# A change to a kernel

A Trainium2 kernel in raw Bass. Each change is traced through the code before it is run; then its result is given, and at the end why.

## The inputs

From the reference program:

~~~python
kernel_name = 'mk_flamingo_gated_d1_seqx_r4_f5d648'
~~~

The reference program's inputs, by name, type and shape:

~~~text
x: float32 [4, 512, 256]
ctx_2048: float32 [4, 512, 512]
g_xattn: float32 [1]
g_ffn: float32 [1]
L0_xattn_w_qkv: float32 [768, 256]
L0_xattn_w_proj: float32 [256, 256]
L0_xattn_b_proj: float32 [256]
L0_ffn_router_w: float32 [256, 8]
L0_ffn_w1: float32 [8, 256, 1024]
L0_ffn_w2: float32 [8, 1024, 256]
L0_ffn_bias: float32 [1, 1, 256]
~~~

## The kernel

This version passes the check below. Parts that the changes do not touch are left out, as marked.

~~~python
from contextlib import ExitStack
import concourse.bass as bass
from concourse import mybir
ALU = mybir.AluOpType
ACT = mybir.ActivationFunctionType
F32 = mybir.dt.float32
F32R = mybir.dt.float32r
BF16 = mybir.dt.bfloat16
U32 = mybir.dt.uint32
I32 = mybir.dt.int32
AX_X = mybir.AxisListType.X
P = 128
B, T, C = 4, 512, 256
H, D = 16, 16
TC = 512
NKEY = TC + T
KT = NKEY // P
QT = T // P
G, HG = 4, 4
NGROUP = B * G
E, F, TOPK = 8, 1024, 2
NTOK = B * T
CAP = NTOK // E
SLOTS = TOPK * CAP
NSLOT = E * SLOTS
ROW = C + TOPK + 1
NPART = 3
PAIRS = [(0, 0), (0, 1), (0, 2), (1, 0), (1, 1), (2, 0)]
KROWS = len(PAIRS) * D
AROWS = KROWS + NPART
EPS = 1e-5
ROOT_SEED = 1597463007.0
NEWTON = 3
NORM_LINKS = 6 + 3 * NEWTON
NOBODY = 1 << 20
DROPPED = 1 << 16
SLOTS_PER_GROUP = 16
STEPS = NGROUP * SLOTS_PER_GROUP
# ... lines 39 to 44 stand in the diff
    behind = 1 <= g <= NGROUP
    if behind and s == 1:
        yield "copy_out", g - 1
    if c < STEPS:
        yield "scores", c
    if 2 <= c <= STEPS and s % 2 == 0:
# ... lines 51 to 69 left out
class Tally:
    def __init__(self):
        self.n, self.reg, self.per = 0, None, 0
    def step(self, m=1):
        self.n += m
    def at(self, d=0):
        return self.n + d if self.reg is None else self.reg * self.per + (self.n + d)
    def begin(self, reg, per):
        self.reg, self.per, self.n0 = reg, per, self.n
    def end(self, turns):
        assert self.n - self.n0 == self.per, (self.n - self.n0, self.per)
        self.n, self.reg = self.n0 + self.per * turns, None
def build(nc, x_in, ctx_kT, ctx_v, g_x, g_f, w_qkvT, w_projT, b_proj, router_w, w1, w2, bias, out):
# ... lines 83 to 87 left out
    def sem(name):
        return stack.enter_context(nc.semaphore(name))
    with stack:
        ident = sb("ident", [P, P], F32)
# ... lines 92 to 96 left out
        gates = sb("gates", [P, 2], F32)
        tanh_g = sb("tanh_g", [P, 2], F32)
        b_row = sb("b_row", [P, C], F32)
        bias_row = sb("bias_row", [P, C], F32)
        x_sb = sb("x_sb", [P, B * QT, C], F32)
# ... lines 102 to 108 left out
        held = sb("held", [P, 2], F32)
        root_t = sb("root_t", [P, QT], F32)
        k6 = sb("k6", [P, H, NKEY], BF16, phase1)
        q6 = sb("q6", [P, H, T], BF16, phase1)
        v_stash = sb("v_stash", [P, 2, B, QT, C], F32, phase1)
        v_ones = sb("v_ones", [P, KT, H, 2 * D], F32, phase1)
# ... lines 115 to 117 left out
        w_p = sb("w_p", [P, 2, C], F32, phase1)
        w_r = sb("w_r", [P, 2, E], F32, phase1)
# ... lines 120 to 124 left out
        neg_parts = sb("neg_parts", [SLOTS_PER_GROUP, NPART, P], BF16, phase1)
# ... lines 126 to 140 left out
        parts = sb("parts", [P, NPART, 4, T], BF16, phase1)
        c_parts = sb("c_parts", [P, NPART, 2, T], BF16, phase1)
        empty = sb("empty", [P, ROW], F32, phase1)
        with ExitStack() as early:
            xn = sb("xn", [P, QT, C], F32, early)
            xnT = sb("xnT", [P, 2, T], F32, early)
            w_qkv = sb("w_qkv", [P, 2, 3 * C], F32, early)
            qk = sb("qk", [P, 4, T], F32, early)
            ctxk = sb("ctxk", [P, 2, T], F32, early)
# ... lines 150 to 159 left out
        w2_p.append([sb(f"w2_{h}1", [P, F // P, C], F32R, phase2) for h in ("hi", "lo")])
        hid = sb("hid", [P, 4, SLOTS], F32, phase2)
        hid_p = [sb(f"hid_{h}", [P, F // P, SLOTS], F32R, phase2) for h in ("hi", "lo")]
        y_sb = [sb(f"y_sb{i}", [P, SLOTS // P, C], F32, phase2) for i in range(2)]
        phase2.close()
        ps = stack.enter_context(nc.psum_tensor("ps", [P, 8, 512], F32))
        q_dram = nc.dram_tensor("q_parts", (B, NPART, C, T), BF16, kind="Internal").ap()
# ... lines 167 to 172 stand in the diff
        consts_done, empty_done, empty_out = sem("consts_done"), sem("empty_done"), sem("empty_out")
        xn_done, xnT_ready, xnT_done = sem("xn_done"), sem("xnT_ready"), sem("xnT_done")
        qkv_ready, qkv_out = sem("qkv_ready"), sem("qkv_out")
        parts_done, cparts_done = sem("parts_done"), sem("cparts_done")
        parts_out, cparts_out = sem("parts_stored"), sem("cparts_stored")
        xb_done = sem("xb_done")
        one_row, k_ones = sem("one_row"), sem("k_ones")
        qk_in = [sem(f"qk_loaded{g}") for g in range(G)]
        shift_in = [sem(f"shift_in{g}") for g in range(G)]
        s_ready, max_done = sem("max_scores_ready"), sem("max_done")
        st_ready, exp_done = sem("scores_ready"), sem("exp_done")
        pv_done, o_copied = sem("pv_done"), sem("o_copied")
        v_set = sem("v_set")
        misc_ready, misc_free = sem("misc_ready"), sem("misc_free")
        shift_done = sem("shift_parts_done")
        x1_done, xd_done = sem("x1_done"), sem("xd_done")
        lexp_done, hot_done, slot_done = sem("lexp_done"), sem("hot_done"), sem("slot_done")
        res_done, res_out, scattered = sem("residual_done"), sem("residual_stored"), sem("scattered")
        w_raw_in = [sem(f"w_raw_in{i}") for i in range(2)]
        xe_in = [sem(f"xe_in{i}") for i in range(2)]
        xeT_ready, xeT_done = sem("xeT_ready"), sem("xeT_done")
        w_hi, w1_lo, w2_lo = sem("w_hi"), sem("w1_lo"), sem("w2_lo")
        h_ready, h_out, hid_done = sem("h_ready"), sem("h_out"), sem("hid_done")
        hhi_done, y_ready, y_done = sem("hhi_done"), sem("y_ready"), sem("y_done")
        tok_done, added, rows_added = sem("tok_done"), sem("added"), sem("rows_added")
        xd_free = sem("xd_free")
        def bank(i, n=1):
            return ps[:, i, :] if n == 1 else ps[:, i:i + n, :]
# ... lines 201 to 203 left out
        MISC = bank(7)
        SPE = SLOTS // P
        FT = F // P
        def run_steps(eng, steps, tallies, turn=TURN):
            steps(0, turn)
            with eng.Fori(0, B - 1) as i:
                for t, per in tallies:
                    t.begin(i, per)
                steps(turn, turn + PERIOD, i)
                for t, per in tallies:
                    t.end(B - 1)
            steps(turn + PERIOD * (B - 1), STEPS + PERIOD)
# ... lines 216 to 249 stand in the diff
                sp.dma_start(w2_raw[k][:, :, :], w2[bass.ds(e, 1)].rearrange("a (k p) c -> p (a k) c", p=P)) \
                    .then_inc(w_raw_in[k], 16)
            def load_rows(e, k):
                sp.dma_start(xe[k][:, :, :], slot_dram[bass.ds(e * SLOTS, SLOTS), :]
                             .rearrange("(s p) c -> p s c", p=P)).then_inc(xe_in[k], 16)
            def load_group(b, g):
                for r, (pq, pk) in enumerate(PAIRS):
                    sp.dma_start(q6[r * D:(r + 1) * D, HG * g:HG * (g + 1), :],
                                 q_dram[bass.ds(b, 1), pq, HG * D * g:HG * D * (g + 1), :]
                                 .rearrange("a (h d) t -> d (a h) t", d=D)).then_inc(qk_in[g], 16)
# ... lines 260 to 282 stand in the diff
                        if what == "scores":
                            st.step(2)
                        elif what == "load":
# ... lines 286 to 293 stand in the diff
            sp.wait_ge(pv_done, NGROUP * KT)
            sp.wait_ge(scattered, B * QT * TOPK * 16)
            load_rows(0, 0)
            load_rows(1, 1)
            def reload(n, k):
# ... lines 299 to 301 left out
                sp.wait_ge(y_done, (n + 1) * SPE + 2)
# ... lines 303 to 308 left out
        def _(pool):
            link_n = Tally()
            def link(ins):
                ins.then_inc(chain_p, 1)
                link_n.step()
                pool.wait_ge(chain_p, link_n.at())
# ... lines 315 to 319 left out
            def copy(dst, src):
                names = {2: "p (a) -> p a", 3: "p (a b) -> p a b", 4: "p (a b c) -> p a b c"}[len(src.shape)]
                units = {k: 1 for k in "abc"[:len(src.shape) - 2]}
# ... lines 323 to 327 left out
            pool.sem_inc(cparts_out, 3 * 16)
            pool.sem_inc(xd_free, 1)
            pool.sem_inc(rows_added, 2)
            link(pool.memset(held_p[:, 9:10], 1.0))
            link(pool.memset(ident[:, :], 0.0))
            pool.affine_select(out=ident[:, :], in_=ident[:, :], compare_op=ALU.not_equal, fill=1.0, base=0,
                               pattern=[[-1, P]], channel_multiplier=1).then_inc(consts_done, 1)
# ... lines 335 to 344 left out
            link(pool.memset(empty[:, :], 0.0))
            pool.memset(empty[:, C + TOPK:ROW], float(NOBODY)).then_inc(empty_done, 1)
            def batch(b):
                pool.wait_ge(ctxk_in, (b + 1) * 16)
                pool.wait_ge(cparts_out, (b + 1) * (3 * 16))
                link(copy(c_parts[:, 0], ctxk[:, :, :]))
                link(pool.tensor_tensor(ctxk[:, :, :], ctxk[:, :, :], c_parts[:, 0], ALU.subtract))
# ... lines 352 to 365 stand in the diff
                    ins = copy(
                        v_ones[:, half * QT:(half + 1) * QT, HG * g:HG * (g + 1), 0:D],
# ... lines 368 to 375 stand in the diff
                link(pool.tensor_tensor(neg_m[:, :], neg_m[:, :], neg_parts[:, 0, :], ALU.subtract))
# ... lines 377 to 390 stand in the diff
                    pool.tensor_tensor(lo, raw, hi, ALU.subtract).then_inc(w1_lo, 1)
            def steps(c0, c1, i=0):
                for c in range(c0, c1):
                    for what, n in steps_at(c):
                        if what in SHARED:
                            turn.step()
                        if what == "norm2" and c >= STEPS:
                            cut_w1(0, 0)
                        if what == "values":
                            pv.step()
                        elif what == "set_v":
                            pool.wait_ge(pv_done, pv.at(-1 - 2 * KT))
                            set_v(i + n // G, n % G)
                        elif what == "turn_max":
                            pool.wait_ge(shift_in[(n - 1) % G], (i + ((n - 1) // G + 1)) * (16 * NPART))
# ... lines 406 to 412 stand in the diff
                                for k in range(TOPK):
                                    pool.indirect_dma_start(
                                        out=slot_dram, out_offset=bass.IndirectOffsetOnAxis(
                                            ap=slot_u[:, t, k:k + 1], axis=0),
                                        in_=xd[:, t, :], in_offset=None,
                                        bounds_check=NSLOT - 1, oob_is_err=False).then_inc(scattered, 16)
                            pool.wait_ge(xd_done, rt.at())
                            rows = x_sb[:, bass.ds(i * QT + n * QT, QT), :]
                            pool.tensor_tensor(rows, rows, spread(bias_row, QT), ALU.add).then_inc(res_done, 1)
                            pool.wait_ge(res_done, rt.at())
# ... lines 423 to 425 left out
                            pool.wait_ge(scattered, rt.at() * (QT * TOPK * 16))
                            touch(2).then_inc(xd_free, 1)
            run_steps(pool, steps, [(pv, G * KT), (turn, TURNS), (rt, 1), (link_n, 3 * G + 2)])
            def add_rows(n, k):
                pool.wait_ge(tok_done, n + 1)
                link(touch(8))
                for s in range(SPE):
                    pool.wait_ge(y_done, n * SPE + (s + 3))
# ... lines 434 to 440 left out
            pool.wait_ge(res_out, B * 16)
            with pool.Fori(0, (E - 2) // 2) as j:
# ... lines 443 to 446 left out
                add_rows(j * 2 + 1, 1)
                link_n.end((E - 2) // 2)
            cut_w1(E - 1, 1)
            add_rows(E - 2, 0)
            add_rows(E - 1, 1)
# ... lines 452 to 474 stand in the diff
                act.wait_ge(misc_ready, turn.at())
                return act.activation(dst, src, ACT.Copy, scale=scale).then_inc(misc_free, 1)
            def cut_high(n, k):
                act.wait_ge(w_raw_in[k], (n - k) * 16 + 32)
                for raw, part in ((w1_raw, w1_p), (w2_raw, w2_p)):
                    for hi, src in zip(pieces(part[k][0]), pieces(raw[k])):
                        act.activation(hi, src, ACT.Copy).then_inc(w_hi, 1)
# ... lines 482 to 487 stand in the diff
                        if what == "scores":
                            kt, pair = c % SLOTS_PER_GROUP // 2, c % 2
                            buf = pexp[kt % NP]
                            if pair == 0:
                                kt_n.step()
                                if c >= 2 * NP:
                                    act.wait_ge(pv_done, kt_n.at(-NP))
                            for j in range(2):
                                st.step()
                                act.wait_ge(st_ready, st.at())
                                act.activation(buf[:, 2 * pair + j, :], bank(4 + j), ACT.Exp).then_inc(exp_done, 1)
                        elif what == "copy_out":
                            oc.step()
                            act.wait_ge(pv_done, oc.at() * KT)
                            act.wait_ge(misc_ready, turn.at())
                            act.activation(o_t[:, :], bank(6), ACT.Copy).then_inc(o_copied, 1)
                        elif what == "turn_max":
                            act.wait_ge(shift_done, tmax.at())
# ... lines 506 to 509 left out
                            evict(x1T[:, int(what[-1]), :])
                        elif what in SHARED:
                            turn.step()
                        elif what == "top2":
                            rt.step()
                            act.wait_ge(misc_free, turn.at())
# ... lines 516 to 523 stand in the diff
                for f in range(FT):
                    act.wait_ge(h_ready, n * FT + (f + 1))
                    act.wait_ge(hid_done, n * FT + (f + 1))
                    act.activation(hid[:, f % 4, :], bank(2 + f % 4), ACT.Gelu_apprx_tanh).then_inc(h_out, 1)
                    act.wait_ge(h_out, n * FT + (f + 5))
                    act.activation(hid_p[0][:, f, :], hid[:, f % 4, :], ACT.Copy).then_inc(hhi_done, 1)
# ... lines 530 to 538 left out
        def _(dve):
            link_n = Tally()
            def link(ins):
                ins.then_inc(chain_v, 1)
                link_n.step()
                dve.wait_ge(chain_v, link_n.at())
            def hold():
                dve.tensor_copy(held[:, 0:1], held[:, 1:2]).then_inc(chain_v, 1)
# ... lines 547 to 549 left out
            def layer_norm(dst, b, done):
                hold()
                for t in range(QT):
                    ins = dve.bn_stats(stats[:, t, :], x_row(b, t))
                link(ins)
                hold()
                for t in range(QT):
                    ins = dve.bn_aggr(meanvar[:, t, :], stats[:, t, :])
                link(ins)
                link(dve.tensor_scalar(var[:, :], meanvar[:, :, 1], EPS, None, ALU.add))
                link(dve.tensor_scalar(rstd[:, :].bitcast(I32), var[:, :].bitcast(I32), -0.5, ROOT_SEED,
                                       ALU.mult, ALU.add))
                for _ in range(NEWTON):
                    link(dve.scalar_tensor_tensor(out=root_t[:, :], in0=rstd[:, :], scalar=-0.5, in1=rstd[:, :],
                                                  op0=ALU.mult, op1=ALU.mult))
                    link(dve.tensor_tensor(root_t[:, :], root_t[:, :], var[:, :], ALU.mult))
                    link(dve.scalar_tensor_tensor(out=rstd[:, :], in0=root_t[:, :], scalar=1.5, in1=rstd[:, :],
                                                  op0=ALU.add, op1=ALU.mult))
                for t in range(QT):
# ... lines 569 to 595 stand in the diff
                dve.wait_ge(s_ready, unit.at())
# ... lines 597 to 602 stand in the diff
            def per_row(x, n, shape):
                return x.rearrange("p (q o) -> p q o", o=1).to_broadcast(shape)
            def steps(c0, c1, i=0):
                for c in range(c0, c1):
                    for what, n in steps_at(c):
                        if what == "max":
                            row_max(n)
# ... lines 610 to 637 left out
                        elif what == "top2":
# ... lines 639 to 652 left out
                            for k in range(TOPK):
                                ins = dve.tensor_tensor(
# ... lines 655 to 659 left out
                            dve.tensor_copy(xd[:, :, C + TOPK:ROW].rearrange("p q o -> p (q o)"),
                                            token_no[:, bass.ds((i + n) * QT, QT)]).then_inc(xd_done, 1)
                        elif what == "ranks":
# ... lines 663 to 671 left out
                            dve.wait_ge(misc_free, turn.at())
# ... lines 673 to 678 left out
                        elif what in SHARED:
                            turn.step()
                        if what == "x1_t1" and c >= STEPS:
                            cut_w2(0, 0, 0)
                            cut_w2(0, 0, 1)
            def cut_w2(n, k, j):
# ... lines 685 to 692 stand in the diff
            def cut_rows(n, k):
                for c in range(2):
                    dve.wait_ge(xeT_ready, n * 2 + (c + 1))
                    link(dve.tensor_copy(xeT[0][:, c, :], bank(c)))
                    dve.tensor_tensor(xeT[1][:, c, :], bank(c), xeT[0][:, c, :], ALU.subtract).then_inc(xeT_done, 1)
                dve.wait_ge(rows_added, n + 1)
                dve.tensor_copy(tok_u[k][:, :], xe[k][:, :, ROW - 1]).then_inc(tok_done, 1)
            def results(n, k):
                for s in range(SPE):
                    dve.wait_ge(y_ready, n * SPE + (s + 1))
                    w = C + s * P // CAP
                    dve.tensor_scalar(y_sb[k][:, s, :], bank(6 + s % 2)[:, 0:C], xe[k][:, s, w:w + 1], None,
                                      ALU.mult).then_inc(y_done, 1)
            def hidden(n, k, first=False):
                for f in range(FT):
                    dve.wait_ge(hhi_done, n * FT + (f + 1))
                    dve.tensor_tensor(hid_p[1][:, f, :], hid[:, f % 4, :], hid_p[0][:, f, :], ALU.subtract) \
                        .then_inc(hid_done, 1)
# ... lines 711 to 718 left out
            with dve.Fori(0, (E - 2) // 2) as j:
                link_n.begin(j, 4)
                expert(j * 2 + 1, 1)
                expert(j * 2 + 2, 0)
                link_n.end((E - 2) // 2)
            expert(E - 1, 1)
            results(E - 1, 1)
        @block.tensor
# ... lines 727 to 755 stand in the diff
                head, qt = g % G * HG + j // QT, j % QT
                if j == 0:
                    pe.wait_ge(qk_in[g % G], (i + (g // G + 1)) * (2 * 16 * len(PAIRS)))
                if u >= 2:
                    pe.wait_ge(max_done, unit.at(-1))
                for half in range(2):
                    mm = pe.matmul(bank(2 * (u % 2) + half), q6[0:KROWS, head, qt * P:(qt + 1) * P],
                                   k6[0:KROWS, head, half * 512:(half + 1) * 512], start=True, stop=True)
                mm.then_inc(s_ready, 1)
                unit.step()
            def take_turn(u=None):
                if u is None:
                    pe.wait_ge(misc_free, turn.at())
                turn.step()
            def turn_max(g, first=False):
                pe.wait_ge(max_done, group_units(g))
                take_turn(0 if first else None)
                pe.transpose(MISC[0:SLOTS_PER_GROUP, 0:P], mx[:, g % 2, :], ident[:, :]).then_inc(misc_ready, 1)
            tm = Tally()
# ... lines 775 to 780 stand in the diff
                    for what, n in steps_at(c):
                        if what == "max":
                            max_scores(n, i)
                        elif what == "scores":
                            g, kt, pair = c // SLOTS_PER_GROUP, s // 2, s % 2
                            if s == 0:
                                pe.wait_ge(shift_in[g % G], (i + (g // G + 1)) * (16 * NPART))
                            for j in range(2):
                                head = g % G * HG + 2 * pair + j
                                if c >= 1:
                                    pe.wait_ge(exp_done, st.at(-1))
# ... lines 792 to 794 left out
                        elif what == "values":
                            g = (c - 1) // SLOTS_PER_GROUP
                            if n == 0:
                                group.step()
                                pe.wait_ge(v_set, group.at())
                                if c >= SLOTS_PER_GROUP:
                                    pe.wait_ge(o_copied, group.at(-1))
                            pv.step()
                            pe.wait_ge(exp_done, pv.at() * HG)
                            for j in range(HG):
                                mm = pe.matmul(bank(6)[j * 2 * D:(j + 1) * 2 * D, :],
# ... lines 806 to 808 left out
                        elif what == "turn_out":
                            pe.wait_ge(o_copied, group.at(to_out(c)))
                            take_turn()
                            for q in range(QT):
                                mm = pe.transpose(MISC[:, q * P:(q + 1) * P], o_t[:, q * P:(q + 1) * P], ident[:, :])
# ... lines 814 to 816 left out
                        elif what in ("attn_t0", "attn_t1", "x1_t0", "x1_t1"):
# ... lines 818 to 824 left out
                            for q in range(QT):
                                mm = pe.transpose(MISC[:, q * P:(q + 1) * P], src[:, q, k * P:(k + 1) * P], ident[:, :])
                            mm.then_inc(misc_ready, 1)
                        elif what in ("proj0", "proj1"):
# ... lines 829 to 831 left out
                            for t in range(2):
                                for k in range(2):
                                    mm = pe.matmul(MISC[:, t * C:(t + 1) * C],
                                                   o_natT[:, k, (2 * j + t) * P:(2 * j + t + 1) * P], w_p[:, k, :],
                                                   start=(k == 0), stop=(k == 1))
                            mm.then_inc(misc_ready, 1)
                        elif what == "router":
                            take_turn()
                            for t in range(QT):
                                for k in range(2):
                                    mm = pe.matmul(MISC[:, t * E:(t + 1) * E], x1T[:, k, t * P:(t + 1) * P],
                                                   w_r[:, k, :], start=(k == 0), stop=(k == 1))
                            mm.then_inc(misc_ready, 1)
                        elif what == "ranks":
                            take_turn()
                            pe.wait_ge(hot_done, rt.at())
                            n16 = TOPK * E
                            for t in range(QT):
                                dst = MISC[:, t * n16:(t + 1) * n16]
                                pe.matmul(dst, below[:, :], hot[:, t, :], start=True, stop=False)
                                for before in range(t):
                                    pe.matmul(dst, ones[:, :], hot[:, before, :], start=False, stop=False)
                                mm = pe.matmul(dst, ones[:, :], carry[:, :], start=False, stop=True)
# ... lines 855 to 865 stand in the diff
                pe.wait_ge(xe_in[k], (n - k) * 8 + 16)
                for c in range(2):
                    for s in range(SPE):
                        mm = pe.transpose(bank(c)[:, s * P:(s + 1) * P], xe[k][:, s, c * P:(c + 1) * P], ident[:, :])
                    mm.then_inc(xeT_ready, 1)
            PASSES = [(0, 0), (0, 1), (1, 0)]
            def hidden(n, k):
                pe.wait_ge(w1_lo, n * 2 + 2)
                pe.wait_ge(xeT_done, (n + 1) * 2)
                for f in range(FT):
                    pe.wait_ge(h_out, n * FT + (f + 1))
                    terms = [(c, a, b) for c in range(2) for a, b in PASSES]
                    for c, a, b in terms:
                        mm = pe.matmul(bank(2 + f % 4), w1_p[k][a][:, c, f * P:(f + 1) * P], xeT[b][:, c, :],
                                       start=(c, a, b) == terms[0], stop=(c, a, b) == terms[-1])
                    mm.then_inc(h_ready, 1)
            def results(n, k):
                pe.wait_ge(w2_lo, n * 2 + 2)
                for s in range(SPE):
                    pe.wait_ge(y_done, n * SPE + (s + 1))
                    terms = [(f, a, b) for f in range(FT) for a, b in PASSES]
                    for f, a, b in terms:
                        if s == 0 and (a, b) == PASSES[0]:
                            pe.wait_ge(hid_done, n * FT + (f + 5))
                        mm = pe.matmul(bank(6 + s % 2)[:, 0:C], hid_p[a][:, f, s * P:(s + 1) * P], w2_p[k][b][:, f, :],
# ... lines 891 to 934 left out
~~~

## The check

Each version is built for the chip and then run in the instruction-level simulator with its race detector on. The run must end, and the outputs must be finite and agree with the reference within bounds. A version can fail by a data race, a semaphore race, a deadlock, NaN or inf, wrong values, a read of memory that it has not written, or a refusal by the build. The simulator fills memory that was never written with NaN and refuses most reads of bytes that still belong to an earlier tile. The race detector takes semaphore waits and drains, with what follows from them, as order. Queue order serves between TensorE's matmuls and transposes, except in the row-tile case below; on another engine it does not order a compute instruction's write after an earlier compute instruction's read, whatever the distance. It also counts as data races, when nothing orders them, two engines on one PSUM bank and 32-partition quadrant, reads included; two matmuls from different row tiles of one tiling mode into one bank and quadrant; and two Pool instructions in which different Q7 cores both read or both write the same 16 partitions, the cores being counted from each operand's start partition. A wait on an engine's compute instruction covers its earlier compute instructions. Most reads of SBUF or PSUM bytes last written under another tensor's name are refused, padding included.

## Change 1, to the kernel above

~~~diff
--- before.py
+++ after.py
@@ -39,6 +39,7 @@
 PERIOD = G * SLOTS_PER_GROUP
 LEAD = 24
 TURN = PERIOD - LEAD
+UNITS_AFTER = {B - 2: (2, 2, 2, 2, 2), B - 1: (2, 2, 2, 4, 4)}
 NP = 4
 def steps_at(c):
     s, p, g = c % SLOTS_PER_GROUP, c % PERIOD, c // SLOTS_PER_GROUP
@@ -167,6 +168,7 @@
         k_dram = nc.dram_tensor("k_parts", (B, NPART, C, NKEY), BF16, kind="Internal").ap()
         slot_dram = nc.dram_tensor("slot_rows", (NSLOT, ROW), F32, kind="Internal").ap()
         chain_v, chain_p = sem("chain_v"), sem("chain_p")
+        x0_in = sem("x0_loaded")
         consts_in, x_in_s, w_in, vctx_in, ctxk_in = (sem(n) for n in (
             "consts_in", "x_loaded", "w_loaded", "vctx_loaded", "ctxk_loaded"))
         gate_in, gates_done = sem("gates_loaded"), sem("gates_done")
@@ -216,34 +218,40 @@
         block = stack.enter_context(nc.Block())
         @block.sync
         def _(sp):
-            sp.sem_inc(parts_out, 6 * 16)
-            sp.dma_start(gates[:, 0:1], g_x.broadcast_to([P, 1])).then_inc(gate_in, 16)
-            sp.dma_start(gates[:, 1:2], g_f.broadcast_to([P, 1])).then_inc(gate_in, 16)
-            sp.dma_start(x_sb[:, :, :], x_in.rearrange("(t p) c -> p t c", p=P)).then_inc(x_in_s, 16)
-            sp.dma_start(w_qkv[:, :, :], w_qkvT.rearrange("(k p) n -> p k n", p=P)).then_inc(w_in, 16)
-            sp.dma_start(b_row[:, :], b_proj.broadcast_to([P, C])).then_inc(consts_in, 16)
-            sp.dma_start(bias_row[:, :], bias.broadcast_to([P, C])).then_inc(consts_in, 16)
-            sp.dma_start(w_p[:, :, :], w_projT.rearrange("(k p) n -> p k n", p=P)).then_inc(consts_in, 16)
-            sp.dma_start(w_r[:, :, :], router_w.rearrange("(k p) n -> p k n", p=P)).then_inc(consts_in, 16)
-            sp.dma_start(v_stash[:, 0, :, :, :].rearrange("p b t c -> p (b t) c"),
-                         ctx_v.rearrange("b (t p) c -> p (b t) c", p=P)).then_inc(vctx_in, 16)
-            sp.wait_ge(one_row, 1)
-            sp.dma_start(k6[KROWS:AROWS, 1:H, :], k6[KROWS:AROWS, 0:1, :].to_broadcast([NPART, H - 1, NKEY])) \
-                .then_inc(k_ones, 16)
-            with sp.Fori(0, B) as b:
+            st, shifts = Tally(), Tally()
+            def load_ctxk(b):
                 sp.wait_ge(cparts_done, b + 1)
-                sp.dma_start(ctxk[:, :, :], ctx_kT[bass.ds(b, 1)].rearrange("a (m p) t -> p (a m) t", p=P)) \
-                    .then_inc(ctxk_in, 16)
+                sp.dma_start(ctxk[:, :, :], ctx_kT[b].rearrange("(m p) t -> p m t", p=P)).then_inc(ctxk_in, 16)
+            def store_parts(b):
                 sp.wait_ge(cparts_done, b + 2)
                 for i in range(NPART):
-                    sp.dma_start(k_dram[bass.ds(b, 1), i, :, 0:TC].rearrange("a (m p) t -> p (a m) t", p=P),
+                    sp.dma_start(k_dram[b, i, :, 0:TC].rearrange("(m p) t -> p m t", p=P),
                                  c_parts[:, i, :, :]).then_inc(cparts_out, 16)
-                sp.wait_ge(parts_done, b + 2)
+                if b + 1 < B:
+                    load_ctxk(b + 1)
+                sp.wait_ge(parts_done, 2 * b + 3)
                 for i in range(NPART):
-                    sp.dma_start(q_dram[bass.ds(b, 1), i].rearrange("a (m p) t -> p (a m) t", p=P),
+                    sp.dma_start(q_dram[b, i].rearrange("(m p) t -> p m t", p=P),
                                  parts[:, i, 0:2, :]).then_inc(parts_out, 16)
-                    sp.dma_start(k_dram[bass.ds(b, 1), i, :, TC:NKEY].rearrange("a (m p) t -> p (a m) t", p=P),
+                sp.wait_ge(parts_done, 2 * b + 4)
+                for i in range(NPART):
+                    sp.dma_start(k_dram[b, i, :, TC:NKEY].rearrange("(m p) t -> p m t", p=P),
                                  parts[:, i, 2:4, :]).then_inc(parts_out, 16)
+            def wait_stored(b):
+                sp.wait_ge(parts_out, 6 * 16 * (b + 2))
+                sp.wait_ge(cparts_out, 3 * 16 * (b + 2))
+            def fill_slots(half):
+                n = NSLOT // P // 2
+                sp.wait_ge(empty_done, 1)
+                sp.dma_start(slot_dram.rearrange("(n p) c -> p n c", p=P)[:, half * n:(half + 1) * n, :],
+                             empty[:, :].rearrange("p (o c) -> p o c", o=1).to_broadcast([P, n, ROW])) \
+                    .then_inc(empty_out, 16)
+            def shift_rows(g):
+                sp.wait_ge(shift_done, shifts.at())
+                for i in range(NPART):
+                    sp.dma_start(q6[KROWS + i:KROWS + i + 1, HG * g:HG * (g + 1), :]
+                                 .rearrange("o h (q t) -> o (h q) t", t=P),
+                                 neg_parts[:, i, :]).then_inc(shift_in[g], 16)
             def load_weights(e, k):
                 sp.dma_start(w1_raw[k][:, :, :], w1[bass.ds(e, 1)].rearrange("a (k p) f -> p (a k) f", p=P)) \
                     .then_inc(w_raw_in[k], 16)
@@ -260,23 +268,37 @@
                     sp.dma_start(k6[r * D:(r + 1) * D, HG * g:HG * (g + 1), :],
                                  k_dram[bass.ds(b, 1), pk, HG * D * g:HG * D * (g + 1), :]
                                  .rearrange("a (h d) t -> d (a h) t", d=D)).then_inc(qk_in[g], 16)
-            sp.wait_ge(parts_out, 6 * 16 * (B + 1))
-            sp.wait_ge(cparts_out, 3 * 16 * (B + 1))
-            for g in range(G):
-                load_group(0, g)
-            sp.wait_ge(empty_done, 1)
-            sp.dma_start(slot_dram.rearrange("(n p) c -> p n c", p=P),
-                         empty[:, :].rearrange("p (o c) -> p o c", o=1).to_broadcast([P, NSLOT // P, ROW])) \
-                .then_inc(empty_out, 16)
+            sp.sem_inc(parts_out, 6 * 16)
+            sp.dma_start(x_sb[:, 0:QT, :], x_in[0:T, :].rearrange("(t p) c -> p t c", p=P)).then_inc(x0_in, 16)
+            sp.dma_start(w_qkv[:, :, :], w_qkvT.rearrange("(k p) n -> p k n", p=P)).then_inc(w_in, 16)
+            load_ctxk(0)
+            sp.dma_start(gates[:, 0:1], g_x.broadcast_to([P, 1])).then_inc(gate_in, 16)
+            sp.dma_start(gates[:, 1:2], g_f.broadcast_to([P, 1])).then_inc(gate_in, 16)
+            sp.dma_start(x_sb[:, QT:, :], x_in[T:, :].rearrange("(t p) c -> p t c", p=P)).then_inc(x_in_s, 16)
+            sp.wait_ge(one_row, 1)
+            sp.dma_start(k6[KROWS:AROWS, 1:H, :], k6[KROWS:AROWS, 0:1, :].to_broadcast([NPART, H - 1, NKEY])) \
+                .then_inc(k_ones, 16)
+            sp.dma_start(b_row[:, :], b_proj.broadcast_to([P, C])).then_inc(consts_in, 16)
+            sp.dma_start(bias_row[:, :], bias.broadcast_to([P, C])).then_inc(consts_in, 16)
+            sp.dma_start(w_p[:, :, :], w_projT.rearrange("(k p) n -> p k n", p=P)).then_inc(consts_in, 16)
+            sp.dma_start(w_r[:, :, :], router_w.rearrange("(k p) n -> p k n", p=P)).then_inc(consts_in, 16)
+            sp.dma_start(v_stash[:, 0, :, :, :].rearrange("p b t c -> p (b t) c"),
+                         ctx_v.rearrange("b (t p) c -> p (b t) c", p=P)).then_inc(vctx_in, 16)
+            store_parts(0)
+            wait_stored(0)
+            load_group(0, 0)
+            fill_slots(0)
+            store_parts(1)
+            load_group(0, 1)
+            fill_slots(1)
             load_weights(0, 0)
-            st, shifts = Tally(), Tally()
-            def shift_rows(g):
-                shifts.step()
-                sp.wait_ge(shift_done, shifts.at())
-                for i in range(NPART):
-                    sp.dma_start(q6[KROWS + i:KROWS + i + 1, HG * g:HG * (g + 1), :]
-                                 .rearrange("o h (q t) -> o (h q) t", t=P),
-                                 neg_parts[:, i, :]).then_inc(shift_in[g], 16)
+            store_parts(2)
+            load_group(0, 2)
+            load_group(0, 3)
+            shifts.step()
+            shift_rows(0)
+            store_parts(3)
+            wait_stored(B - 1)
             def steps(c0, c1, i=0):
                 for c in range(c0, c1):
                     for what, n in steps_at(c):
@@ -286,8 +308,8 @@
                             sp.wait_ge(st_ready, st.at(-4))
                             load_group(i + n // G, n % G)
                         elif what == "turn_max":
+                            shifts.step()
                             shift_rows(n % G)
-            shift_rows(0)
             run_steps(sp, steps, [(st, 2 * PERIOD), (shifts, G)], turn=2)
             sp.wait_ge(st_ready, 2 * STEPS)
             load_weights(1, 1)
@@ -352,14 +374,6 @@
                 link(copy(c_parts[:, 1], ctxk[:, :, :]))
                 pool.tensor_tensor(c_parts[:, 2], ctxk[:, :, :], c_parts[:, 1], ALU.subtract) \
                     .then_inc(cparts_done, 1)
-            with pool.Fori(0, B - 1) as b:
-                link_n.begin(b, 3)
-                batch(b)
-                link_n.end(B - 1)
-            batch(B - 1)
-            pool.memset(v_ones[:, :, :, D:2 * D], 1.0).then_inc(consts_done, 1)
-            pool.wait_ge(vctx_in, 16)
-            pool.wait_ge(qkv_out, 6 * (B + 1))
             pv, turn, rt = Tally(), Tally(), Tally()
             def set_v(b, g):
                 for half in range(2):
@@ -368,8 +382,6 @@
                         v_stash[:, half, bass.ds(b, 1), :, HG * D * g:HG * D * (g + 1)]
                         .rearrange("p o t (h d) -> p (o t) h d", d=D))
                 ins.then_inc(v_set, 1)
-            for g in range(G):
-                set_v(0, g)
             def cut_max():
                 pool.wait_ge(misc_free, turn.at())
                 link(copy(neg_parts[:, 0, :], neg_m[:, :]))
@@ -377,14 +389,25 @@
                 link(copy(neg_parts[:, 1, :], neg_m[:, :]))
                 pool.tensor_tensor(neg_parts[:, 2, :], neg_m[:, :], neg_parts[:, 1, :], ALU.subtract) \
                     .then_inc(shift_done, 1)
-            turn.step()
-            cut_max()
+            with pool.Fori(0, B - 1) as b:
+                link_n.begin(b, 3)
+                batch(b)
+                link_n.end(B - 1)
+            pool.memset(v_ones[:, :, :, D:2 * D], 1.0).then_inc(consts_done, 1)
+            pool.wait_ge(vctx_in, 16)
+            pool.wait_ge(qkv_out, 6 + 2)
+            for g in range(G):
+                set_v(0, g)
+            batch(B - 1)
             pool.wait_ge(gates_done, 1)
             pool.wait_ge(consts_in, 4 * 16)
             pool.tensor_scalar(bias_row[:, :], bias_row[:, :], tanh_g[:, 1:2], None, ALU.mult)
             link(pool.tensor_scalar(b_row[:, :], b_row[:, :], tanh_g[:, 0:1], None, ALU.mult))
             pool.wait_ge(xn_done, B)
             pool.tensor_tensor(x_sb[:, :, :], x_sb[:, :, :], spread(b_row, B * QT), ALU.add).then_inc(xb_done, 1)
+            pool.wait_ge(qkv_out, 6 * B + 2)
+            turn.step()
+            cut_max()
             def cut_w1(n, k):
                 for j, (lo, raw, hi) in enumerate(zip(pieces(w1_p[k][1]), pieces(w1_raw[k]), pieces(w1_p[k][0]))):
                     pool.wait_ge(w_hi, n * 4 + (j + 1))
@@ -406,7 +429,7 @@
                             cut_max()
                         elif what == "scatter":
                             rt.step()
-                            pool.wait_ge(empty_out, 16)
+                            pool.wait_ge(empty_out, 2 * 16)
                             pool.wait_ge(slot_done, rt.at())
                             hold(0)
                             for t in range(QT):
@@ -452,23 +475,9 @@
         @block.scalar
         def _(act):
             act.sem_inc(qkv_out, 6)
-            act.sem_inc(xnT_done, 2)
             act.sem_inc(h_out, 4)
             act.wait_ge(gate_in, 32)
             act.activation(tanh_g[:, :], gates[:, :], ACT.Tanh).then_inc(gates_done, 1)
-            with act.Fori(0, B) as b:
-                for k in range(2):
-                    act.wait_ge(xnT_ready, b * 2 + (k + 1))
-                    act.activation(xnT[:, k, :], bank(k), ACT.Copy).then_inc(xnT_done, 1)
-                act.wait_ge(parts_done, b + 1)
-                for m in range(4):
-                    act.wait_ge(qkv_ready, b * 6 + (m + 1))
-                    act.activation(qk[:, m, :], bank(2 + m), ACT.Copy, scale=D ** -0.5 if m < 2 else 1.0) \
-                        .then_inc(qkv_out, 1)
-                for j in range(2):
-                    act.wait_ge(qkv_ready, b * 6 + (5 + j))
-                    act.activation(v_stash[:, 1, bass.ds(b, 1), 2 * j:2 * j + 2, :].rearrange("p o t c -> p (o t c)"),
-                                   bank(6 + j), ACT.Copy).then_inc(qkv_out, 1)
             st, kt_n, turn, oc, rt, tmax = (Tally() for _ in range(6))
             def evict(dst, scale=1.0, src=MISC):
                 turn.step()
@@ -482,6 +491,27 @@
             def turn_max():
                 tmax.step()
                 evict(neg_m[:, :], -1.0, MISC[0:SLOTS_PER_GROUP, 0:P])
+            def project(b, last=False):
+                for k in range(2):
+                    act.wait_ge(xnT_ready, b * 2 + (k + 1))
+                    act.activation(xnT[:, k, :], bank(6 + k), ACT.Copy).then_inc(xnT_done, 1)
+                for j in range(2):
+                    act.wait_ge(qkv_ready, b * 6 + (j + 1))
+                    act.activation(v_stash[:, 1, bass.ds(b, 1), 2 * j:2 * j + 2, :].rearrange("p o t c -> p (o t c)"),
+                                   bank(6 + j), ACT.Copy).then_inc(qkv_out, 1)
+                for m in range(4):
+                    if m % 2 == 0:
+                        act.wait_ge(parts_done, b * 2 + (m // 2 + 1))
+                        act.wait_ge(parts_out, b * (6 * 16) + 3 * 16 * (m // 2 + 1))
+                    act.wait_ge(qkv_ready, b * 6 + (m + 3))
+                    scale = D ** -0.5 if m < 2 else 1.0
+                    act.activation(qk[:, m, :], bank(4 + m % 2), ACT.Copy, scale=scale)
+                    act.activation(parts[:, 0, m, :], bank(4 + m % 2), ACT.Copy, scale=scale).then_inc(qkv_out, 1)
+                    if last and m == 2:
+                        turn_max()
+            with act.Fori(0, B - 1) as b:
+                project(b)
+            project(B - 1, last=True)
             def steps(c0, c1, i=0):
                 for c in range(c0, c1):
                     for what, n in steps_at(c):
@@ -516,8 +546,7 @@
                             act.activation(lexp[:, :, :], lshift[:, :, :], ACT.Exp).then_inc(lexp_done, 1)
                         if what == "proj0" and c >= STEPS:
                             cut_high(0, 0)
-            turn_max()
-            act.wait_ge(parts_done, B + 1)
+            act.wait_ge(parts_done, 2 * B + 2)
             act.wait_ge(cparts_done, B + 1)
             run_steps(act, steps, [(st, 2 * PERIOD), (kt_n, G * KT), (turn, TURNS), (oc, G), (rt, 1), (tmax, G)])
             def hidden(n):
@@ -569,27 +598,12 @@
                     ins = dve.tensor_scalar(dst[:, t, 0:C], x_row(b, t), meanvar[:, t, 0:1],
                                             rstd[:, t:t + 1], ALU.subtract, ALU.mult)
                 ins.then_inc(done, 1)
-            def cut(b):
-                dve.wait_ge(qkv_out, b * 6 + 10)
-                dve.wait_ge(parts_out, (b + 1) * (6 * 16))
-                link(dve.tensor_copy(parts[:, 0], qk[:, :, :]))
-                link(dve.tensor_tensor(qk[:, :, :], qk[:, :, :], parts[:, 0], ALU.subtract))
-                link(dve.tensor_copy(parts[:, 1], qk[:, :, :]))
-                dve.tensor_tensor(parts[:, 2], qk[:, :, :], parts[:, 1], ALU.subtract).then_inc(parts_done, 1)
-            dve.sem_inc(parts_done, 1)
-            dve.sem_inc(hid_done, 4)
-            dve.sem_inc(y_done, 2)
-            dve.memset(k6[KROWS:P, 0:1, :], 1.0).then_inc(one_row, 1)
-            link(dve.memset(held[:, :], 0.0))
-            dve.wait_ge(x_in_s, 16)
-            layer_norm(xn, 0, xn_done)
-            with dve.Fori(0, B - 1) as b:
-                link_n.begin(b, NORM_LINKS + 3)
-                dve.wait_ge(xnT_ready, (b + 1) * 2)
-                layer_norm(xn, b + 1, xn_done)
-                cut(b)
-                link_n.end(B - 1)
-            cut(B - 1)
+            def cut(b, half):
+                dve.wait_ge(qkv_out, b * 6 + (10 + 2 * half))
+                x, part = qk[:, 2 * half:2 * half + 2, :], parts[:, :, 2 * half:2 * half + 2, :]
+                link(dve.tensor_tensor(x, x, part[:, 0], ALU.subtract))
+                link(dve.tensor_copy(part[:, 1], x))
+                dve.tensor_tensor(part[:, 2], x, part[:, 1], ALU.subtract).then_inc(parts_done, 1)
             unit, turn, rt = Tally(), Tally(), Tally()
             def row_max(u):
                 unit.step()
@@ -597,6 +611,31 @@
                 group, j = u // SLOTS_PER_GROUP, u % SLOTS_PER_GROUP
                 dve.reduce_max(mx[:, group % 2, j:j + 1], bank(2 * (u % 2), 2).rearrange("p a t -> p (a t)"),
                                AX_X).then_inc(max_done, 1)
+            def next_batch(b):
+                dve.wait_ge(xnT_ready, (b + 1) * 2)
+                layer_norm(xn, b + 1, xn_done)
+            dve.sem_inc(parts_done, 2)
+            dve.sem_inc(hid_done, 4)
+            dve.sem_inc(y_done, 2)
+            dve.memset(k6[KROWS:P, 0:1, :], 1.0).then_inc(one_row, 1)
+            link(dve.memset(held[:, :], 0.0))
+            dve.wait_ge(x0_in, 16)
+            layer_norm(xn, 0, xn_done)
+            dve.wait_ge(x_in_s, 16)
+            with dve.Fori(0, B - 2) as b:
+                link_n.begin(b, NORM_LINKS + 4)
+                next_batch(b)
+                cut(b, 0)
+                cut(b, 1)
+                link_n.end(B - 2)
+            for b, counts in UNITS_AFTER.items():
+                if b + 1 < B:
+                    next_batch(b)
+                for point, count in enumerate(counts):
+                    for _ in range(count):
+                        row_max(unit.n)
+                    if point in (2, 4):
+                        cut(b, point // 2 - 1)
             def wait_turn():
                 turn.step()
                 dve.wait_ge(misc_ready, turn.at())
@@ -685,8 +724,6 @@
                 dve.wait_ge(w_hi, n * 4 + (j + 3))
                 dve.tensor_tensor(pieces(w2_p[k][1])[j], pieces(w2_raw[k])[j], pieces(w2_p[k][0])[j],
                                   ALU.subtract).then_inc(w2_lo, 1)
-            for u in range(LEAD):
-                row_max(u)
             turn.step()
             run_steps(dve, steps, [(unit, PERIOD), (turn, TURNS), (rt, 1),
                                    (link_n, G + NORM_LINKS + 1 + 8 + 4)])
@@ -727,29 +764,6 @@
         def _(pe):
             pe.wait_ge(w_in, 16)
             pe.wait_ge(consts_done, 1)
-            with pe.Fori(0, B) as b:
-                pe.wait_ge(xn_done, b + 1)
-                for k in range(2):
-                    pe.wait_ge(xnT_done, b * 2 + (k + 1))
-                    for t in range(QT):
-                        mm = pe.transpose(bank(k)[:, t * P:(t + 1) * P], xn[:, t, k * P:(k + 1) * P], ident[:, :])
-                    mm.then_inc(xnT_ready, 1)
-                pe.wait_ge(xnT_done, b * 2 + 4)
-                for m in range(4):
-                    pe.wait_ge(qkv_out, b * 6 + (m + 1))
-                    for k in range(2):
-                        mm = pe.matmul(bank(2 + m), w_qkv[:, k, m * P:(m + 1) * P], xnT[:, k, :],
-                                       start=(k == 0), stop=(k == 1))
-                    mm.then_inc(qkv_ready, 1)
-                for j in range(2):
-                    pe.wait_ge(qkv_out, b * 6 + (5 + j))
-                    for t in range(2):
-                        for k in range(2):
-                            mm = pe.matmul(bank(6 + j)[:, t * C:(t + 1) * C],
-                                           xnT[:, k, (2 * j + t) * P:(2 * j + t + 1) * P], w_qkv[:, k, 2 * C:3 * C],
-                                           start=(k == 0), stop=(k == 1))
-                    mm.then_inc(qkv_ready, 1)
-            pe.wait_ge(qkv_out, 6 * (B + 1))
             unit, st, pv, turn, group, rt = (Tally() for _ in range(6))
             def max_scores(u, i=0):
                 g, j = u // SLOTS_PER_GROUP, u % SLOTS_PER_GROUP
@@ -775,6 +789,41 @@
             def group_units(g):
                 tm.step()
                 return tm.at() * SLOTS_PER_GROUP
+            def project(b, counts=()):
+                def units(point):
+                    if counts:
+                        for _ in range(counts[point]):
+                            max_scores(unit.n)
+                pe.wait_ge(xn_done, b + 1)
+                pe.wait_ge(qkv_out, b * 6 + 2)
+                for k in range(2):
+                    for t in range(QT):
+                        mm = pe.transpose(bank(6 + k)[:, t * P:(t + 1) * P], xn[:, t, k * P:(k + 1) * P], ident[:, :])
+                    mm.then_inc(xnT_ready, 1)
+                pe.wait_ge(xnT_done, b * 2 + 2)
+                for j in range(2):
+                    for t in range(2):
+                        for k in range(2):
+                            mm = pe.matmul(bank(6 + j)[:, t * C:(t + 1) * C],
+                                           xnT[:, k, (2 * j + t) * P:(2 * j + t + 1) * P], w_qkv[:, k, 2 * C:3 * C],
+                                           start=(k == 0), stop=(k == 1))
+                    mm.then_inc(qkv_ready, 1)
+                units(0)
+                for m in range(4):
+                    pe.wait_ge(qkv_out, b * 6 + (5 + m))
+                    for k in range(2):
+                        mm = pe.matmul(bank(4 + m % 2), w_qkv[:, k, m * P:(m + 1) * P], xnT[:, k, :],
+                                       start=(k == 0), stop=(k == 1))
+                    mm.then_inc(qkv_ready, 1)
+                    units(m + 1)
+                    if m == 2 and len(counts) and b == B - 1:
+                        turn_max(0, first=True)
+            with pe.Fori(0, B - 2) as b:
+                project(b)
+            pe.wait_ge(k_ones, 16)
+            for b, counts in UNITS_AFTER.items():
+                project(b, counts)
+            pe.wait_ge(qkv_out, 6 * (B + 1))
             def steps(c0, c1, i=0):
                 for c in range(c0, c1):
                     s = c % SLOTS_PER_GROUP
@@ -855,11 +904,6 @@
                             mm.then_inc(misc_ready, 1)
             def to_out(c):
                 return -1 if c < STEPS else 0
-            pe.wait_ge(k_ones, 16)
-            for u in range(LEAD):
-                max_scores(u)
-                if u == SLOTS_PER_GROUP + 2:
-                    turn_max(0, first=True)
             run_steps(pe, steps, [(unit, PERIOD), (st, 2 * PERIOD), (pv, G * KT), (turn, TURNS), (group, G),
                                   (rt, 1), (tm, G)])
             def rows(n, k):
~~~

### Trace

1. The diff in order.
   - `UNITS_AFTER`: max units folded into batches 2 and 3, with semaphore `x0_in`.
   - SP: loads reordered, `x_sb` split in two. `store_parts(b)` splits q and k stores of `parts` on `parts_out`; `fill_slots` has two halves.
   - Group loads and `shift_rows(0)` are placed between stores, and `shifts.step()` moves.
   - Pool: `batch(B-1)`, `set_v` and the first `cut_max` move; the `empty_out` wait becomes 32.
   - ACT: `project` uses banks 6, 7 for transposes and V, banks 4, 5 for q and k, and writes `parts[:, 0]`. The `xnT_done` preset is gone.
   - DVE: `cut` in halves, `parts_done` preset 2, row maxima folded in.
   - PE: `project` with the new waits, and the old LEAD loop removed.

2. Unit counts. Batch 2 gives 2+2+2+2+2 = 10 and batch 3 gives 2+2+2+4+4 = 14, together 24 = LEAD. PE takes units 0..9, then 10..23, and DVE takes the same. Unit 16 is the first of group 1 and comes after m=2 of batch 3. `turn_max(0, first=True)` then waits `max_done` 16 with 20 units issued. These counts agree.

3. DVE links. `layer_norm` has NORM_LINKS, and two `cut` halves have 2 links each, so `link_n.begin(b, NORM_LINKS + 4)` is right.

4. Can the start deadlock?
   - SP `load_ctxk(0)` waits `cparts_done` 1, whose preset is in a left-out line. The old loop waited for the same value at b=0.
   - `store_parts(0)` waits `cparts_done` 2 (Pool batch 0), then `parts_done` 3 and 4 (preset 2 plus two cuts).
   - Pool `batch(3)` waits `cparts_out` 192 = preset 48 + three batches. `store_parts(2)` supplies the last and also loads ctxk 3. Both precede SP's wait in `shift_rows(0)`.
   - Pool's `cut_max` needs `qkv_out` 26, the V evictions of batch 3, and one `misc_free` from ACT. ACT's `turn_max()` follows m=2, and its transpose needs 16 row maxima, all of which DVE does before `cut(3, 0)`. Units 16..19 on PE need maxima through 18, after `cut(3, 0)`, which waits `qkv_out` 28, the m=1 eviction. ACT has passed it. No cycle shows.

5. Value of `qkv_out`. The preset is 6. In batch b ACT increments in the order V0, V1, m0, m1, m2, m3, so the values are 6b+7, 6b+8, 6b+9, 6b+10, 6b+11, 6b+12. Two other readers confirm this: `cut(b, half)` waits 6b+10 and 6b+12, after m1 and m3. Pool waits `6 + 2` before `set_v(0, g)`, after V1 of batch 0.

6. Banks 6 and 7. PE waits `b * 6 + 2` before the transposes; for b=1 this is 8, V1 of batch 0 evicted. For the V matmuls it waits `xnT_done` 2b+2, both ACT copies out of banks 6 and 7. ACT overwrites `xnT` in batch 1 only after `xnT_ready` 3. That increment comes from a PE transpose issued behind the batch 0 matmuls, and the Trainium skill's TensorE page says matmuls complete in program order. Both are closed.

7. Banks 4 and 5. Is the old content read before it is overwritten? PE has `pe.wait_ge(qkv_out, b * 6 + (5 + m))` before `pe.matmul(bank(4 + m % 2), ...)`.
   - m=0 waits 6b+5 = 6(b-1)+11, previous m2 evicted from bank 4. Right.
   - m=1 waits 6b+6, previous m3 evicted from bank 5. Right.
   - m=2 writes bank 4, last used by m=0 of this batch. Its eviction is 6b+9, but the wait is 6b+7, which is V0.
   - m=3 writes bank 5 and needs 6b+10, but the wait is 6b+8, which is V1.

8. Does another wait cover m=2 in batch 0? After m=0 the loop calls `units(m + 1)`, and with `counts=()` that emits nothing. PE goes m0, m1, m2 with waits 5, 6, 7. Value 7 arrives when ACT finishes copying bank 6. ACT then still has the bank 7 copy and, for m=0, `act.activation(qk[:, 0, :], bank(4), ...)` and `act.activation(parts[:, 0, 0, :], bank(4), ...)`. Neither has signalled. ACT's own wait, `qkv_ready` b*6+3, only orders its read after the m=0 matmul, not before the m=2 one. So the m=2 write into bank 4 and the two ACT reads of bank 4 are unordered, on all four quadrants. The same holds for m=3 and bank 5. The PSUM page of the Trainium skill says TensorE writing a bank and quadrant that ScalarE reads at once is a collision, with reads mostly wrong. Batch 1 repeats it at value 13 against the needed 15. In batches 2 and 3 the units wait on `max_done`, and DVE reaches a `qkv_out` wait only in `cut(b, 0)` after point 2, so m=2 is still uncovered.

9. The split stores. In batch 1, ACT waits `parts_out` 96+48 = 144 for the first half: preset 96 plus three q stores of batch 0. The three k stores are issued without SP waiting on the q stores, and nothing makes ACT's wait come before them. Their increments can help meet 144 while a q store is in flight; the DMA page of the Trainium skill warns of two DMAs sharing one semaphore. This is a possible semaphore race, but it lies one batch later than step 8.

10. Remaining places. `fill_slots` covers two halves of the slots, 16 each, matching `2 * 16`. `k_ones` is waited before the first max unit. `x0_in` guards batch 0, and `x_in_s` is waited by DVE before batch 1's rows. Pool adds to `x_sb` after `xn_done` 4, which follows that wait on DVE. Nothing closes or replaces step 8.

11. Weighing. The bank 4 overlap occurs in batch 0 with no order on any schedule, while the `parts_out` threshold needs batch 1. Overwritten q parts would also give wrong values, but the race detector should speak before the outputs are compared. The forecast is a data race between the PE m=2 matmul and ACT's read of bank 4.

Verdict before the run: it fails with a data race (chance of passing: 4 in 100).

### Result

The version failed with a data race.

~~~text
PsumBankConflict: PSUM bank conflict (core 0): Activation READ(ps) and the earlier PE WRITE(ps) both use PSUM bank 4, partitions 0-31, and nothing orders them: the earlier instruction is PE instruction #22 and engine Activation is only synchronized with PE instructions through #18.
Prior Instruction I-3623 :  PE Matmult out=[dt.float32@ps_set+2048:[[4096, 128], [1, 512]]] in=[dt.float32@xnT_set+512:[[1024, 128], [1, 512]], dt.float32@w_qkv_set+1024:[[1536, 128], [1, 128]]] start_tensor_calc=False stop_tensor_calc=True tile_size=(128, 128) tile_position=(0, 0)  update:S[qkv_ready]++1
Current Instruction I-1044 : ACT Activation wait:S[qkv_ready]>=R[Activation_tmp_1041] out=[dt.float32@qk_set:[[2048, 128], [1, 512]]] in=[dt.float32@ps_set+2048:[[4096, 128], [1, 512]], 0, 0.25, 0] func=ActivationFunctionType.Copy 
~~~

## Trying a fix

Step 8: PE #22 is the second m=2 matmul of batch 0, and #18 the last m=0 one, for whose bank 4 read Activation waits. Waits must be 6b+9 and 6b+10. Step 9's `parts_out` slip recurs between batches, so SP must wait before both groups of stores.

~~~diff
--- before.py
+++ after.py
@@ -231,8 +231,10 @@
                     load_ctxk(b + 1)
                 sp.wait_ge(parts_done, 2 * b + 3)
+                sp.wait_ge(parts_out, 6 * 16 * (b + 1))
                 for i in range(NPART):
                     sp.dma_start(q_dram[b, i].rearrange("(m p) t -> p m t", p=P),
                                  parts[:, i, 0:2, :]).then_inc(parts_out, 16)
                 sp.wait_ge(parts_done, 2 * b + 4)
+                sp.wait_ge(parts_out, 6 * 16 * (b + 1) + 3 * 16)
                 for i in range(NPART):
                     sp.dma_start(k_dram[b, i, :, TC:NKEY].rearrange("(m p) t -> p m t", p=P),
@@ -811,5 +813,5 @@
                 units(0)
                 for m in range(4):
-                    pe.wait_ge(qkv_out, b * 6 + (5 + m))
+                    pe.wait_ge(qkv_out, b * 6 + (5 + m + m // 2 * 2))
                     for k in range(2):
                         mm = pe.matmul(bank(4 + m % 2), w_qkv[:, k, m * P:(m + 1) * P], xnT[:, k, :],
~~~

The offsets become 5, 6, 9, 10, so both ACT reads of banks 4 and 5 precede each overwrite; the m=2 wait also covers V1 before `turn_max` takes bank 7. The SP waits put each group's increments after those counted by ACT. They need only stores already issued, so no cycle forms. The early `load_weights(0, 0)` and `cut_max` rest on left-out allocations; a reused buffer there is the main remaining risk. Chance of passing: 77 in 100.

The patched version passed the check.

The run confirms the corrected counts: the bank conflict is gone, and the left-out allocations that the forecast feared did no harm in the simulator; the patched version was not run on a chip. The bank wait cures the fault. The two `parts_out` waits mend step 9's doubt by the code, but no run tested them alone. They give up keeping both groups of stores in flight; a semaphore for the q stores would keep that.

## Why change 1 failed

The deciding rule comes from the code: a matmul must be ordered, by its own wait or by another, after the eviction of its bank's last tenant, which for m=2 and m=3 belongs to the same batch. The removed code used `bank(2 + m)`, one bank for each m, where `b * 6 + (m + 1)` named the previous batch's eviction. A chip would be harmed (not run): k can overwrite q before it is copied.

The trace in hindsight. The forecast was right, by the real cause. Steps 7 and 8 decided it: they set the wait for 7 against the needed 9 and found no other cover, and the message confirms them.

Step 4 rested on a left-out line for the `cparts_done` preset. The patched version's pass settles its deadlock doubts for the order that the simulator ran.

Step 9's doubt recounts correctly: the batch 1 wait is 96 + 48 = 144, and k stores could help fill it. No run shows it as a failure, because the bank conflict was met first and the patch then mended both places together. That the check would have reported it is therefore not shown.

To carry over. When a change folds several results of one loop body onto fewer PSUM banks, recount for each matmul which increment marks the eviction of the bank's last tenant, including a tenant from the same trip. When two store streams share one DMA semaphore, check whether one stream can fill the count meant for the other.
